# A change to a kernel

A Trainium2 kernel in raw Bass. Each change is traced through the code before it is run; then its result is given, and at the end why.

## The inputs

From the reference program:

~~~python
kernel_name = 'mk_pixart_seq_d1_seqx_r4_8f379d'
~~~

The reference program's inputs, by name, type and shape:

~~~text
x: float32 [8, 512, 256]
cond_1024: float32 [8, 256]
ctx_1024: float32 [8, 64, 256]
L0_xcond_ln_gamma: float32 [256]
L0_xcond_ln_beta: float32 [256]
L0_xcond_Wq: float32 [256, 256]
L0_xcond_Wk: float32 [256, 256]
L0_xcond_Wv: float32 [256, 256]
L0_xcond_router_W: float32 [768, 3]
L0_xcond_router_b: float32 [3]
L0_xcond_e_w1: float32 [3, 768, 512]
L0_xcond_e_b1: float32 [3, 512]
L0_xcond_e_w2: float32 [3, 512, 256]
L0_xcond_e_b2: float32 [3, 256]
L0_xcond_gate_w1: float32 [768, 256]
L0_xcond_gate_b1: float32 [256]
L0_xcond_gate_w2: float32 [256, 256]
L0_xcond_gate_b2: float32 [256]
L0_xcond_out_w: float32 [256, 256]
L0_xcond_out_b: float32 [256]
~~~

## The kernel

This version passes the check below. Parts that the changes do not touch are left out, as marked.

~~~python
from contextlib import ExitStack
import concourse.bass as bass
from concourse import mybir
F32 = mybir.dt.float32
F32R = mybir.dt.float32r
ALU = mybir.AluOpType
ACT = mybir.ActivationFunctionType
AX_X = mybir.AxisListType.X
PART = 128
LN_EPS = 1e-05
SPLIT_PASSES = ((0, 0), (0, 1), (1, 0))
HI, LO = 0, 1
def build(nc, x, cond, ctx, ln_gamma, ln_beta, Wq, Wk, Wv, router_W, router_b,
          e_w1, e_b1, e_w2, e_b2, gate_w1, gate_b1, gate_w2, gate_b2, out_w, out_b, out):
    B, T, H = x.shape
    NP = ctx.shape[1]
    E, _, R = e_w1.shape
    KC = H // PART
    NT = T // PART
    GB = H // PART
    EB = R // PART
    NB = GB + E * EB
    NCOL = NB * PART
    RP = 4
    TURN0 = 1
    NPAIR = B // 2
    STACK0 = 3
    assert 2 * NP == PART and B * NP == 512 and T == 512 and KC == 2
    FIRST = [0] + [GB + EB * e for e in range(E)]
    COUNT = [GB] + [EB] * E
    COLS = [slice(f * PART, (f + n) * PART) for f, n in zip(FIRST, COUNT)]
    NG = 1 + E
    GROUP_OF = [g for g in range(NG) for _ in range(COUNT[g])]
    FIRST_NORM = (2, 3)
    NORM_SLOTS = ((8, 13), (7, 9)) + (B - 2) * ((4, 9),)
    SUM_SLOTS = ((), (10, 12)) + (B - 2) * ((10, 12),)
    QUADS = 4
    QROWS = PART // QUADS
    assert QUADS * KC * QROWS == H
    LAG = 2
    SLOTS = B * NB
    EARLY = 2
    es = ExitStack()
    with es:
        def sb(name, shape, dt=F32):
            return es.enter_context(nc.sbuf_tensor(name, shape, dt))
        def sem(name):
            return es.enter_context(nc.semaphore(name))
        NJ = T // QROWS
        HRING = 3
        SC = NP + 2 * RP
        VGAP = 16
        VCOL = VGAP + NCOL
        ROUTER = slice(GB * PART, GB * PART + RP)
        VCOLS = [slice(0, ROUTER.stop)] + [slice(VGAP + c.start, VGAP + c.stop) for c in COLS[1:]]
        VDST = [COLS[0]] + VCOLS[1:]
        NROWS = NB + 4 * KC + E * KC + B * KC
        ident = sb("ident", [PART, PART])
        ones8 = sb("ones8", [8, PART])
        zb = sb("zb", [PART, NB, B])
        cols = sb("cols", [PART, NROWS])
        part_red = sb("part_red", [NP, 2, NJ])
        whole_red = sb("whole_red", [NP, 2, NJ])
        w1n = sb("w1n", [PART, 2, KC, NCOL], F32R)
        w2 = sb("w2", [PART, 2, E * EB, H], F32R)
        gw2 = sb("gw2", [PART, 2, GB, H], F32R)
        vw = sb("vw", [PART, 2, NCOL], F32R)
        nx = sb("nx", [PART, 2, 2, KC, T], F32R)
        h = sb("h", [PART, HRING, 2, T], F32R)
        wT = sb("wT", [PART, 2, T], F32R)
        hf = sb("hf", [PART, 2, T])
        nxf = sb("nxf", [PART, KC, T])
        xn = sb("xn", [PART, NT, H])
        xq = sb("xq", [PART, NJ, H // QUADS])
        quad = sb("quad", [PART, NJ, H // QUADS])
        soft = sb("soft", [NP, T])
        wfull = sb("wfull", [NP, T])
        p_bc12 = sb("p_bc12", [PART, E - 1, T])
        qk_pair = sb("qk_pair", [PART, KC, B - STACK0, 2, NP], F32R)
        qkr = sb("qkr", [PART, 2, KC, STACK0, SC], F32R)
        vr = sb("vr", [PART, SC], F32R)
        ve = sb("ve", [PART, NT])
        vw_pair = sb("vw_pair", [PART, 2, VCOL], F32R)
        xhat0 = quad[:, :, :].rearrange("p j c -> p (j c)").rearrange("p (t h) -> p t h", t=NT)
        quad_blocks = quad[:, :, :].rearrange("p j (k a) -> p k j a", k=KC)
        xq_blocks = xq[:, :, :].rearrange("p j (k a) -> p k j a", k=KC)
        warm = h[:, HRING - 1, LO, 0:2 * PART]
        nxf_blocks = nxf[:, :, :].rearrange("p k (j b) -> p k j b", b=QROWS)
        soft_blocks = soft[:, :].rearrange("p (j a) -> p j a", a=QROWS)
        logit_blocks = soft_blocks[0:QROWS, :, :]
        b2o = sb("b2o", [PART, KC, E])
        gb2_half = sb("gb2_half", [PART, KC])
        silu_of_one = sb("silu_of_one", [8, 1])
        rows = hf[0:NROWS, 0, 0:PART]
        RK = 3 * KC
        router_rows = hf[0:RK, 0, PART:PART + E * PART]
        gw2_raw = hf[:, 1, :].rearrange("p (k n) -> p k n", k=GB)
        C_B1, C_GAMMA, C_BETA = 0, NB, NB + KC
        C_B2 = C_BETA + KC
        C_COND = C_B2 + E * KC
        C_GB2 = C_COND + B * KC
        C_OUTB = C_GB2 + KC
        wr = sb("wr", [PART, 3 * KC, RP])
        rb_bc = sb("rb_bc", [8, E])
        lb = sb("lb", [8, RP])
        lb_diag = sb("lb_diag", [8, B, RP])
        lb_bc = sb("lb_bc", [PART, B, RP])
        stats = sb("stats", [PART, NT, 6])
        mv = sb("mv", [PART, NT, 2])
        rstd = sb("rstd", [PART, NT])
        minus_half = sb("minus_half", [PART, NT])
        red3 = sb("red3", [QROWS, 4, NJ])
        upper_red = red3[:, 0:2, :]
        lg = sb("lg", [QROWS, NJ, RP])
        lge = sb("lge", [QROWS, NJ, E])
        ph_pair = sb("ph_pair", [2 * QROWS, RP * NJ])
        ph, phT = ph_pair[0:QROWS, :], ph_pair[QROWS:2 * QROWS, :]
        ph_et = ph[:, 0:E * NJ].rearrange("p (e j) -> p j e", j=NJ)
        red_nx = sb("red_nx", [PART, E, NT])
        rg = sb("rg", [PART, KC, E - 1])
        CT = 32
        cond_cols = sb("cond_cols", [PART, KC, CT])
        betas = cond_cols[:, :, B:2 * B]
        z_rows = sb("z_rows", [PART, PART])
        lg_nx = sb("lg_nx", [QROWS, NJ, E])
        prod = nxf[:, :, :].rearrange("p k n -> p (k n)").rearrange("p (t i c) -> p t i c", t=NT, i=KC)
        xn_parts = xn[:, :, :].rearrange("p t (i c) -> p t i c", i=KC)
        rdiff_dram = nc.dram_tensor("rdiff_dram", [E - 1, H], F32, kind="Internal").ap()
        xhat_dram = nc.dram_tensor("xhat_dram", [T, H], F32, kind="Internal").ap()
        prob_dram = nc.dram_tensor("prob_dram", [RP, T], F32, kind="Internal").ap()
        WORK = 5120 + 8
        gap = sb("gap", [PART, 8])
        raw = ExitStack()
        w1v = raw.enter_context(nc.sbuf_tensor("w1v", [PART, KC, VCOL], F32))
        vT = raw.enter_context(nc.sbuf_tensor("vT", [PART, KC, B * NP], F32))
        STAGES = 3
        stage = raw.enter_context(nc.sbuf_tensor("stage", [PART, STAGES, KC, 512], F32))
        work = raw.enter_context(nc.sbuf_tensor("work", [PART, WORK], F32))
# ... lines 139 to 159 left out
        HI_STAGE = (None, 2, 0, 1)
        stage_hi = sb("stage_hi", [PART, STAGES, KC, 512], F32R)
        kept = sb("kept", [PART, 3584])
        VGATE = VCOLS[0].stop
        HIGHS = KC * VGATE + KC * (B * NP - PART)
# ... lines 165 to 168 left out
        VREST = KC * (B * NP - PART)
# ... lines 170 to 172 left out
        VSPLITS = ("w1v1", "w1v3", "w1v2", "w1v0", "vT")
        VSPLIT = {n: i + 1 for i, n in enumerate(VSPLITS)}
        bank = [es.enter_context(nc.psum_tensor(f"bank{i}", [PART, 512], F32)) for i in range(8)]
        GT_BANK = (4, 6)
        PAIR_BANK = (7, 7, 7, 7)
        FIRST_PAIR_BANK = (4, 3, 7, 7)
        B2_BANK = 6
        ZBIAS_BANK = (2, 5, 7, 7)
        ZB, AB, MB = (0, 1, 2), (3, 4, 5), (6, 7)
        LAST_BANKS = (AB[2], MB[1], AB[0], AB[1])
# ... lines 183 to 217 left out
        s_h = sem("s_h")
        s_hlo = sem("s_hlo")
        s_w2f = sem("s_w2f")
        s_w2 = sem("s_w2")
# ... lines 222 to 232 left out
        def stage_of(kind, g):
            u = staged.index((kind, g))
            transfers = sum(1 if k == "c" else QUADS for k, _ in staged[u % STAGES:u + 1:STAGES])
            return u % STAGES, (s_stage[u % STAGES], 16 * transfers)
        FIRST_PLAN = {0: ["b2o","ewT0"], 1: ["zt1"], 2: ["b2+","rm_+"], 3: ["owhi","fold0","owlo","ewt1","shi2"], 4: ["zb2","zc2","px_","ehi1","slo2+","elo1+","pr_"], 5: ["zt2","za2"], 6: ["rb","ewt2","fold1","split3","ehi2","elo2+"], 7: ["xt","vwp3"], 8: ["fold2","nx","vsplit1"], 9: ["zb3","zc3","sc+","vsplit3"], 10: ["zt3","za3","vsplit2"], 11: ["ex+", "wg"], 12: ["whi+"], 13: ["wlo+"]}
        SECOND_PLAN = {0: ["lg_+"], 1: ["px_+"], 2: ["pr_", "vsplit0"], 3: ["vsplit4"], 4: ["nx"], 6: ["vwp0", "sc+"], 7: ["vwp1+"], 8: ["ex", "wg"], 9: ["vwp2+"], 10: ["wlo"], 11: ["whi", "vwp3"], 12: ["lg+"], 13: ["pr"]}
        THIRD_PLAN = {0: ["px_"], 2: ["nx"], 3: ["rs"], 5: ["sc"], 7: ["wg"], 8: ["ex"], 9: ["wlo"], 10: ["whi"], 11: ["lg"],
                      12: ["pr"], 13: ["px"]}
        EVEN_PLAN = {2: ["nx"], 3: ["rs"], 5: ["sc"], 7: ["wg"], 8: ["ex"], 9: ["wlo"], 10: ["whi"], 11: ["lg"], 12: ["pr"],
                     13: ["px"]}
        ODD_PLAN = {2: ["nx"], 3: ["vwp0", "rs"], 4: ["vwp1+"], 5: ["sc"], 7: ["vwp2", "wg"], 8: ["ex"], 9: ["wlo"],
                    10: ["whi"], 11: ["lg", "vwp3"], 12: ["pr"], 13: ["px"]}
        PLANS = (FIRST_PLAN, SECOND_PLAN, THIRD_PLAN)
        PE_STEPS = ("sc", "lg", "vwp", "b2", "fold", "zb", "zt")
        def plan(engine, b, j, when):
# ... lines 248 to 250 left out
            for now in at.get(j, ()) if nxt < B else ():
# ... lines 252 to 294 left out
                else:
# ... lines 296 to 298 left out
                    steps += [(f, *args) for f in post.get(engine, []) if when == late]
            if when == "post" and engine == "act" and j == GB + LAG - 1:
                steps.append(("gate_tanh", b))
            if when == "post" and engine == "act" and j == GB + LAG + 1:
                steps.append(("gate_factor", b))
            sums = []
# ... lines 305 to 320 left out
        def run_plan(steps, engine, b, j, when):
            for name, *args in plan(engine, b, j, when):
                steps[name](*args)
        PREP = {n: i + 1 for i, n in enumerate(
            ("wkT", "wqT", "pT0", "gT0", "pT1", "gT1", "qk0", "cols", "qk1", "vT0", "vT1", "lb", "lb_bc"))}
        PV = {n: i + 1 for i, n in enumerate(("wkT", "pT0", "pT1", "cols", "qk0", "qk1", "lb", "lb_bc"))}
        PA = {n: i + 1 for i, n in enumerate(("wqT", "pT0", "gT0", "pT1", "gT1", "qk0", "qk1", "vT0", "vT1"))}
        def x_written(b):
            return (s_x1w, 16) if b == TURN0 else (s_xhw, 16 * (b - TURN0))
        def x_turned(b):
            return (s_x1r, 16 * QUADS) if b == TURN0 else (s_xhr, 16 * QUADS * (b - TURN0))
        def quad_rows(v):
            if len(v.shape) == 2:
                return v.rearrange("(q k a) n -> k q a n", k=KC, a=QROWS)
            return v.rearrange("(q k a) -> k q a", k=KC, a=QROWS)
        def quad_cols(m):
            return m.rearrange("p (q k a) -> p k q a", k=KC, a=QROWS)
# ... lines 338 to 344 left out
        ROW_LOADS = len(small) + 2
        def load_router(eng):
            eng.dma_start(router_rows[0:KC, :].rearrange("k (q c) -> k q c", q=QUADS),
                          router_W[0:H, :].rearrange("(q k a) e -> k q (a e)", k=KC, a=QROWS)).then_inc(s_rows, 16)
            eng.dma_start(router_rows[KC:RK, :], router_W[H:3 * H, :].rearrange("(k p) e -> k (p e)", p=PART))\
                .then_inc(s_rows, 16)
        def load_expert_bias(eng):
            src = e_b2.rearrange("e (q k a) -> k e q a", k=KC, a=QROWS)
            for k in range(KC):
                dst = rows[C_B2 + k * E:C_B2 + (k + 1) * E, :].rearrange("e (q a) -> e q a", a=QROWS)
                eng.dma_start(dst, src[k]).then_inc(s_eb2, 16)
        def load_rows(eng, name):
            first, src = small[name]
            dst = rows[first:first + src.shape[0], :]
            if len(src.shape) == 3:
                dst = dst.rearrange("k (q a) -> k q a", a=QROWS)
            eng.dma_start(dst, src).then_inc(s_rows, 16)
        def quad_view(tokens, q):
            cols = slice(q * (H // QUADS), (q + 1) * (H // QUADS))
            return tokens.rearrange("(j b) h -> b j h", b=QROWS)[:, :, cols]
        def half_tokens(m):
            return slice(m * NJ // KC, (m + 1) * NJ // KC)
        def quad_of(tile, q):
            return tile[q * QROWS:(q + 1) * QROWS, :, :]
# ... lines 369 to 385 left out
            def load_x(b):
                if 1 <= b <= TURN0:
                    sp.wait_ge(s_xhat, b)
                elif b > TURN0:
                    sp.wait_ge(*x_written(b - 1))
                if b > STACK0:
                    sp.wait_ge(s_rsum, (E - 1) * (b - STACK0))
                by_rows = "(p t) h -> p t h" if b < TURN0 else "(t p) h -> p t h"
                sp.dma_start(xn[:, :, :], x[b].rearrange(by_rows, p=PART)).then_inc(s_x, 16)
            def load_xq(b):
                if b >= 1:
                    sp.wait_ge(s_out, 16 * QUADS * b)
                for q in range(QUADS):
                    sp.dma_start(quad_of(xq, q), quad_view(x[b], q)).then_inc(s_xq, 16)
            def store_p(b):
                sp.wait_ge(s_ph, b + 1)
                if b >= 1:
                    sp.wait_ge(s_pbc, 32 * b)
                sp.dma_start(prob_dram.rearrange("e (j b) -> (e j) b", b=QROWS).rearrange("(g c) b -> c g b", c=QROWS),
                             phT[:, :].rearrange("c (g b) -> c g b", b=QROWS)).then_inc(s_pw, 16)
            def load_p(b):
                sp.wait_ge(s_pw, 16 * (b + 1))
                if b >= 1:
                    sp.wait_ge(s_comb, 2 * E * b)
                else:
                    sp.wait_ge(s_owq, KC)
                sp.dma_start(p_bc[0], prob_dram[0].partition_broadcast(PART)).then_inc(s_pbc, 16)
                sp.dma_start(p_bc12[:, :, :].rearrange("p e t -> p (e t)"),
                             prob_dram[1:E].rearrange("e t -> (e t)").partition_broadcast(PART)).then_inc(s_pbc, 16)
            def first_layer(g, part):
                w = gate_w1 if g == 0 else e_w1[g - 1]
                return w[part * H:(part + 1) * H, :]
            def square(w):
                return w.rearrange("(k p) n -> p k n", p=PART)
            def load_w1v(g):
                sp.dma_start(w1v[:, :, VDST[g]], square(first_layer(g, 1))).then_inc(s_w1v[g], 16)
# ... lines 422 to 493 left out
            def store(b):
                sp.wait_ge(s_o, KC * (b + 1))
                for q in range(QUADS):
                    sp.dma_start(quad_view(out[b], q), quad_of(xq, q)).then_inc(s_out, 16)
            def store_half(b, m):
                sp.wait_ge(s_o, KC * b + m + 1)
                for q in range(QUADS // 2):
                    sp.dma_start(quad_view(out[b], q)[:, half_tokens(m), :],
                                 quad_of(xq, q)[:, half_tokens(m), :]).then_inc(s_out, 16)
# ... lines 503 to 533 left out
        def h_tile(s, part):
            return h[:, s % HRING, part, :]
        last_w2 = nxf[:, 0, 0:H]
        @blk.tensor
        def _(pe):
            readers = {}
            def take(i, last_reader=None):
                if i in readers:
                    pe.wait_ge(*readers[i])
                readers[i] = last_reader
                return bank[i]
            def split_product(dst, pairs, first=True, last=True):
                n = len(pairs) * len(SPLIT_PASSES)
                i = 0
                for lhs, rhs in pairs:
                    for a, c in SPLIT_PASSES:
                        mm = pe.matmul(dst, lhs(a), rhs(c), start=first and i == 0, stop=last and i == n - 1)
                        i += 1
                return mm
            def x_transpose(b):
                pe.wait_ge(s_xhat, b + 1)
                for k in range(KC):
                    dst = take(MB[k], (s_nf, KC * b + k + 1))
                    for t in range(NT):
                        mm = pe.transpose(dst[:, t:NT * PART:NT], xhat0[:, t, k * PART:(k + 1) * PART], ident[:, :])
                mm.then_inc(s_xT, 1)
# ... lines 560 to 580 left out
            def logits(b):
                pe.wait_ge(s_wT, b + 1)
                pe.wait_ge(s_vr, 32 * (b + 1))
                pe.matmul(bank[MB[0]][0:SC, :], vr[:, :], wT[:, b % 2, :], start=b >= STACK0, stop=True,
                          skip_group_check=True).then_inc(s_lg, 1)
# ... lines 586 to 626 left out
            def anchor_product(g):
                i, arrived = stage_of("c", g)
                pe.wait_ge(*arrived)
                dst = take(ZBIAS_BANK[g], (s_zb, g + 1))
                for k in range(KC):
                    for c in range(COUNT[g]):
                        mm = pe.matmul(dst[c * CT:(c + 1) * CT, 0:PART], cond_cols[:, k, :],
                                       stage[:, i, k, c * PART:(c + 1) * PART], start=k == 0, stop=k == KC - 1,
                                       skip_group_check=True)
                mm.then_inc(s_zbc, 1)
            def anchor_turn(g):
                pe.wait_ge(s_zcp, g + 1)
                n = COUNT[g] * CT
                pe.transpose(bank[ZBIAS_BANK[g]][:, PART:PART + n], z_rows[0:n, :], ident[0:n, 0:n]).then_inc(s_zbt, 1)
            def b2_product():
                pe.wait_ge(s_owq, KC)
                pe.wait_ge(s_pv, PV["cols"])
                dst = take(B2_BANK, (s_b2o, 1))
                for m in range(KC):
                    for k in range(KC):
                        mm = pe.matmul(dst[:, m * E:(m + 1) * E], ow_raw[:, k, m * PART:(m + 1) * PART],
                                       cols[:, C_B2 + k * E:C_B2 + (k + 1) * E], start=k == 0, stop=k == KC - 1)
                mm.then_inc(s_b2p, 1)
# ... lines 650 to 652 left out
            def prep(name, mm):
                nonlocal done
                done += 1
                assert PREP[name] == done
                mm.then_inc(s_prep, 1)
            def product(name, i, reader, lhs, rhs, n=B * NP, m=PART):
                dst = take(i, reader)
                for k in range(KC):
                    mm = pe.matmul(dst[0:m, 0:n], lhs(k), rhs(k), start=k == 0, stop=k == KC - 1)
                prep(name, mm)
            def turn(name, i, reader, raw):
                dst = take(i, reader)
                for j in range(KC):
                    for k in range(KC):
                        mm = pe.transpose(dst[:, j * H + k:(j + 1) * H:KC], raw[:, k, j * PART:(j + 1) * PART], ident[:, :])
                prep(name, mm)
            def keep_busy(n):
                for _ in range(n):
                    pe.matmul(bank[7][:, 0:2 * PART], warm[:, 0:PART], warm, start=True, stop=True)
            pe.wait_ge(s_warm, 1)
            keep_busy(12)
            pe.wait_ge(s_pool0, 2)
            pe.wait_ge(s_wk, 16)
            turn("wkT", 0, (s_pv, PV["wkT"]), wk_raw)
            pe.wait_ge(s_wq, 16)
            turn("wqT", 1, (s_pa, PA["wqT"]), wq_raw)
            def context(n):
                pe.wait_ge(s_ctx[n], 16)
                for k in range(KC):
                    dst = take(2 + k, (s_pa, PA[f"pT{n}"]) if k else (s_pv, PV[f"pT{n}"]))
                    for t in range(2):
                        mm = pe.transpose(dst[:, t:2 * PART:2], ctx_raw[:, 2 * n + t, k * PART:(k + 1) * PART], ident[:, :])
                prep(f"pT{n}", mm)
            def weight_product(i):
                dst = take(GT_BANK[i], (s_pa, PA[f"gT{i}"]))
                for j in range(KC):
                    for k in range(KC):
                        mm = pe.matmul(dst[:, j * PART:(j + 1) * PART], wkT[:, k, j * PART:(j + 1) * PART],
                                       quad_cols(wqT[:, k, :])[:, i, :, :], start=k == 0, stop=k == KC - 1)
                prep(f"gT{i}", mm)
            keep_busy(2)
            context(0)
            pe.wait_ge(s_pv, PV["wkT"])
            pe.wait_ge(s_pa, PA["wqT"])
            weight_product(0)
            context(1)
            weight_product(1)
            def keys(i):
                product(f"qk{i}", i, (s_pv, PV[f"qk{i}"]),
                        lambda j: gT[:, j, i * PART:(i + 1) * PART], lambda j: pT[:, j, :])
            def values(j):
                product(f"vT{j}", 2 + j, (s_pa, PA[f"vT{j}"]), lambda k: wv_raw[:, k, j * PART:(j + 1) * PART],
                        lambda k: pT[:, k, :])
            pe.wait_ge(s_pv, PV["pT1"])
            pe.wait_ge(s_pa, PA["pT1"])
            keys(0)
            pe.wait_ge(s_rows, 16 * ROW_LOADS)
            pe.wait_ge(s_eb2, 16 * KC)
            dst = take(5, (s_pv, PV["cols"]))
            pe.transpose(dst[:, 0:NROWS], rows, ident[0:NROWS, 0:NROWS])
            for e in range(E):
                mm = pe.transpose(dst[:, NROWS + e * RK:NROWS + (e + 1) * RK], router_rows[:, e:E * PART:E],
                                  ident[0:RK, 0:RK])
            prep("cols", mm)
            pe.wait_ge(s_pa, PA["gT1"])
            keys(1)
            pe.wait_ge(s_wv, 16)
            values(0)
            x_transpose(0)
            values(1)
            pe.wait_ge(s_pv, PV["cols"])
            pe.wait_ge(s_betas, 1)
            dst = take(5, (s_pv, PV["lb"]))
            for k in range(KC):
                pe.matmul(dst[0:B, 0:RP], cond_cols[:, k, 0:B], wr[:, 2 * KC + k, :], start=k == 0, stop=False)
            for k in range(KC):
                mm = pe.matmul(dst[0:B, 0:RP], betas[:, k, :], wr[:, k, :], start=False, stop=k == KC - 1)
            prep("lb", mm)
            pe.wait_ge(s_pv, PV["qk1"])
            pe.wait_ge(s_pool0, 7)
            scores(0)
            anchor_product(0)
            pe.wait_ge(s_pv, PV["lb"])
            prep("lb_bc", pe.matmul(take(5, (s_pv, PV["lb_bc"]))[:, 0:B * RP], ones8[:, :],
                                    lb_diag[:, :, :].rearrange("p b c -> p (b c)"), start=True, stop=True))
            pe.wait_ge(s_pa, PA["vT1"])
            pair_product(0, 0)
            anchor_turn(0)
            pair_product(0, 1)
            def first_layer_nx(s):
                b, j = divmod(s, NB)
                g = GROUP_OF[j]
                if b == 0 and j == FIRST[g]:
                    pe.wait_ge(s_w1hi, g + 1)
                    pe.wait_ge(s_w1lo, g + 1)
                if j == 0:
                    pe.wait_ge(s_nlo, KC * (b + 1))
                    pe.wait_ge(s_nhi, KC * (b + 1))
                if s == SLOTS - 1:
                    pe.wait_ge(s_h, 2 * (s - 2))
                dst = (bank[ZB[s % 3]] if s >= 3 else take(ZB[s % 3]))[:, :]
                block = slice(j * PART, (j + 1) * PART)
                split_product(dst, [(lambda part, k=k: w1n[:, part, k, block],
                                     lambda part, k=k: nx[:, b % 2, part, k, :]) for k in range(KC)], last=False)
            def first_layer_evidence(s):
                b, j = divmod(s, NB)
                g = GROUP_OF[j]
                if j == 0:
                    pe.wait_ge(s_wT, b + 1)
                if j == FIRST[g]:
                    pe.wait_ge(s_dup[g], 32 * (b + 1))
                for part in (HI, LO):
                    mm = pe.matmul(bank[ZB[s % 3]][:, :], vw[:, part, j * PART:(j + 1) * PART],
                                   wT[:, b % 2, :], start=False, stop=part == LO)
                mm.then_inc(s_z, 1)
            def second_half(s, m):
                b, j = divmod(s, NB)
                g = GROUP_OF[j]
                c = j - FIRST[g]
                place = AB[(2 * (NG * b + g) + m) % 3]
                if c == 0:
                    take(place, (s_tg, 2 * b + m + 1) if g == 0 else (s_comb, 2 * (E * b + g - 1) + m + 1))
                half = slice(m * PART, (m + 1) * PART)
                for i, (w, a) in enumerate(SPLIT_PASSES):
                    lhs = gw2[:, w, c, half] if g == 0 else w2[:, w, j - GB, half]
                    mm = pe.matmul(bank[place][:, :], lhs, h_tile(s, a), start=c == 0 and i == 0,
                                   stop=c == COUNT[g] - 1 and i == 2)
                return mm
            def second_layer(s):
                b, j = divmod(s, NB)
                g = GROUP_OF[j]
                c = j - FIRST[g]
                pe.wait_ge(s_hlo, s + 1)
                if b == 0 and g == 0 and c == 0:
                    pe.wait_ge(s_gwhi, GB)
                    pe.wait_ge(s_gwlo, GB)
                if b == 0 and g > 0 and c % 2 == 0:
                    pe.wait_ge(s_flo, 2 * (g - 1) + c // 2 + 1)
                    pe.wait_ge(s_fhi, 2 * (g - 1) + c // 2 + 1)
                for m in range(KC):
                    mm = second_half(s, m)
                    if m == 0 and c == COUNT[g] - 1:
                        mm.then_inc(s_acc, 1)
                if c == COUNT[g] - 1:
                    mm.then_inc(s_acc, 1)
                else:
                    mm.then_inc(s_w2, 1)
            def last_group():
                for p, place in enumerate(LAST_BANKS):
                    m, i = divmod(p, 2)
                    half = slice(m * PART, (m + 1) * PART)
                    tokens = slice(i * T // 2, (i + 1) * T // 2)
                    o = take(place)[:, tokens]
                    for s in range(SLOTS - EB, SLOTS - 1):
                        pe.wait_ge(s_h, 2 * (s + 1))
                        for n, (w, a) in enumerate(((HI, HI), (LO, HI), (HI, LO))):
                            if a == LO:
                                pe.wait_ge(s_hlo, s + 1)
                            pe.matmul(o, w2[:, w, s - (B - 1) * NB - GB, half], h_tile(s, a)[:, tokens],
                                      start=s == SLOTS - EB and n == 0, stop=False)
                    pe.wait_ge(s_w2f, 1)
                    pe.wait_ge(s_h, 2 * SLOTS - 1)
                    pe.matmul(o, last_w2[:, half], hf[:, (SLOTS - 1) % 2, tokens], start=False, stop=True)\
                      .then_inc(s_acc, 1)
            first_layer_nx(0)
            first_layer_nx(1)
            anchor_product(1)
            pair_product(0, 2)
            for s in range(SLOTS + LAG):
                b, j = divmod(s, NB)
                if s < SLOTS:
                    if s == 0:
                        first_layer_evidence(s)
                        logits(0)
                    run_plan(steps, "pe", b, j, "pre")
                    if s >= EARLY:
                        first_layer_nx(s)
                    run_plan(steps, "pe", b, j, "mid")
                    if s > 0:
                        first_layer_evidence(s)
                if LAG <= s < SLOTS - EB + LAG:
                    second_layer(s - LAG)
            last_group()
        def h_free(eng, s):
            b, j = divmod(s, NB)
            g = GROUP_OF[j]
            if j == FIRST[g] + COUNT[g] - 1:
                eng.wait_ge(s_acc, 2 * (NG * b + g + 1))
            else:
                eng.wait_ge(s_w2, s + 1 - (NG * b + g))
        @blk.scalar
        def _(act):
# ... lines 845 to 847 left out
            def nx_hi(b):
                if b == 1:
                    act.wait_ge(s_fold, 2 * E)
                for k in range(KC):
                    act.wait_ge(s_nf, KC * b + k + 1)
                    if b >= 2 and k == 0:
                        act.wait_ge(s_z, NB * (b - 1))
                    act.copy(nx[:, b % 2, HI, k, :], nxf[:, k, :]).then_inc(s_nhi, 1)
            def score_low(b):
                act.wait_ge(s_sc, b + 1)
                act.wait_ge(s_wT, b)
                act.copy(wfull[:, :], bank[MB[0]][NP:2 * NP, :]).then_inc(s_sclow, 1)
            def exp(b):
                act.wait_ge(s_d, b + 1)
                act.activation(soft[:, :], soft[:, :], ACT.Exp, scale=H ** -0.5).then_inc(s_e, 1)
            def w_hi(b):
                act.wait_ge(s_wc, b + 1)
                if b >= 2:
                    act.wait_ge(s_z, NB * (b - 1))
                act.copy(wT[0:NP, b % 2, :], wfull[:, :]).then_inc(s_whi, 1)
            def exp_router(b):
                act.wait_ge(s_d3, b + 1)
                act.activation(lge[:, :, :], lg[:, :, 0:E], ACT.Exp).then_inc(s_e3, 1)
            def pair_hi(pair, g):
                act.wait_ge(s_vwp, NG * pair + g + 1)
                if pair >= 1:
                    act.wait_ge(s_dup[g], 32 * 2 * pair)
                    if g == 0:
                        act.wait_ge(s_vr, 32 * 2 * pair)
                src = bank[(PAIR_BANK if pair else FIRST_PAIR_BANK)[g]]
                act.copy(vw_pair[:, HI, VCOLS[g]], src[:, 0:VCOLS[g].stop - VCOLS[g].start]).then_inc(s_phi, 1)
            def out_hi():
                act.wait_ge(s_owq, KC)
                act.copy(ow[HI], ow_raw).then_inc(s_owhi, 1)
            def ew_hi(e):
                act.wait_ge(s_ewT, e + 1)
                act.copy(ew[HI], ewT).then_inc(s_ehi, 1)
            def fold_hi(e):
                for i in range(2):
                    act.wait_ge(s_fold, 2 * e + i + 1)
                    act.copy(w2[:, HI, e * EB + 2 * i:e * EB + 2 * i + 2, :].rearrange("p i h -> p (i h)"),
                             bank[MB[i]][:, :]).then_inc(s_fhi, 1)
            def gate_tanh(b):
                if b == 0:
                    act.wait_ge(s_b2o, 1)
                else:
                    act.wait_ge(s_base, KC * b)
                for m in range(KC):
                    u = 2 * NG * b + m
                    act.wait_ge(s_acc, u + 1)
                    act.activation(tg[:, m, :], bank[AB[u % 3]][:, :], ACT.Tanh, scale=0.5,
                                   bias=gb2_half[:, m:m + 1]).then_inc(s_tg, 1)
            def gate_factor(b):
                for m in range(KC):
                    act.wait_ge(s_tg, KC * b + m + 1)
                    act.activation(tg[:, m, :], tg[:, m, :], ACT.Copy, bias=1.0).then_inc(s_gate, 1)
            def w1_hi(g):
                i, arrived = stage_of("n", g)
                act.wait_ge(*arrived)
                act.copy(w1n[:, HI, :, COLS[g]], stage[:, i, :, 0:COUNT[g] * PART]).then_inc(s_w1hi, 1)
# ... lines 908 to 917 left out
            def z_copy(g):
                n = COUNT[g] * CT
                act.wait_ge(s_zbc, g + 1)
                if g >= 1:
                    act.wait_ge(s_zbt, g)
                act.copy(z_rows[0:n, :], bank[ZBIAS_BANK[g]][0:n, 0:PART]).then_inc(s_zcp, 1)
            def z_add(g):
                act.wait_ge(s_zbt, g + 1)
                z = bank[ZBIAS_BANK[g]][:, PART:PART + COUNT[g] * CT].rearrange("p (j c) -> p j c", c=CT)[:, :, 0:B]
                for c in range(COUNT[g]):
                    block = FIRST[g] + c
                    ins = act.activation(zb[:, block, :], z[:, c, :], ACT.Identity, bias=cols[:, C_B1 + block:C_B1 + block + 1])
                ins.then_inc(s_zb, 1)
# ... lines 931 to 933 left out
            def prep(name, dst, i):
                act.wait_ge(s_prep, PREP[name])
                act.copy(dst, bank[i][:, :]).then_inc(s_pa, 1)
            def keys_hi(i):
                act.wait_ge(s_prep, PREP[f"qk{i}"])
                src = bank[i][:, :].rearrange("p (b n) -> p b n", b=B)
                act.copy(qkr[:, HI, i, :, 0:NP], src[:, 0:STACK0, :])
                act.copy(qk_pair[:, i, :, HI, :], src[:, STACK0:, :]).then_inc(s_pa, 1)
            prep("wqT", wqT.rearrange("p k n -> p (k n)"), 1)
            def context_copy(n):
                act.wait_ge(s_prep, PREP[f"pT{n}"])
                act.copy(pT[:, 1, n * 2 * PART:(n + 1) * 2 * PART], bank[3][:, 0:2 * PART]).then_inc(s_pa, 1)
            def weight_copy(i):
                act.wait_ge(s_prep, PREP[f"gT{i}"])
                act.copy(gT[:, :, i * PART:(i + 1) * PART],
                         bank[GT_BANK[i]][:, 0:H].rearrange("p (j c) -> p j c", j=KC)).then_inc(s_pa, 1)
# ... lines 950 to 975 left out
            pair_hi(0, 2)
            for s in range(SLOTS):
                b, j = divmod(s, NB)
                run_plan(steps, "act", b, j, "pre")
# ... lines 980 to 987 left out
                act.activation(hf[:, s % 2, :], z, ACT.Silu, bias=zb[:, j, b:b + 1]).then_inc(s_h, 1)
                if HRING <= s < SLOTS - 1:
                    h_free(act, s - HRING)
                if s < SLOTS - 1:
                    act.activation(h_tile(s, HI), z, ACT.Silu, bias=zb[:, j, b:b + 1]).then_inc(s_h, 1)
                run_plan(steps, "act", b, j, "post")
# ... lines 994 to 999 left out
        def _(dve):
            chain = 0
            def link(ins):
                nonlocal chain
                chain += 1
                ins.then_inc(s_vc, 1)
                dve.wait_ge(s_vc, chain)
# ... lines 1007 to 1028 left out
            def affine(b, k, src):
                dve.tensor_scalar(nxf[:, k, :], src, cols[:, C_GAMMA + k:C_GAMMA + k + 1],
                                  cols[:, C_BETA + k:C_BETA + k + 1], ALU.mult, ALU.add).then_inc(s_nf, 1)
            def nx_full(b):
                dve.wait_ge(s_xT, b + 1)
                if b >= 1:
                    dve.wait_ge(s_nhi, KC * b)
                    dve.wait_ge(s_nlo, KC * b)
                for k in range(KC):
                    affine(b, k, bank[MB[k]][:, :])
            def x_turn(b):
                dve.wait_ge(*x_turned(b))
                dve.wait_ge(s_nhi, KC * b)
                dve.wait_ge(s_nlo, KC * b)
                dve.transpose(nxf_blocks, quad_blocks).then_inc(s_turn, 1)
                dve.wait_ge(s_turn, b - TURN0 + 1)
                for k in range(KC):
                    affine(b, k, nxf[:, k, :])
            def y_turn(b):
                dve.wait_ge(s_y, KC * (b + 1))
                dve.transpose(quad_blocks, acc_blocks).then_inc(s_yq, 1)
            def nx_lo(b):
                if b >= 2:
                    dve.wait_ge(s_z, NB * (b - 1))
                for k in range(KC):
                    dve.wait_ge(s_nhi, KC * b + k + 1)
                    dve.tensor_tensor(nx[:, b % 2, LO, k, :], nxf[:, k, :],
                                      nx[:, b % 2, HI, k, :].bitcast(F32), ALU.subtract).then_inc(s_nlo, 1)
            def over_last(v, n):
                return v.unsqueeze(2).broadcast_to([v.shape[0], NJ, n])
            def both_halves(kind, op):
                link(dve.tensor_copy(upper_red[:, kind, :], part_red[QROWS:NP, kind, :]))
                link(dve.tensor_tensor(whole_red[0:QROWS, kind, :], part_red[0:QROWS, kind, :], upper_red[:, kind, :], op))
# ... lines 1062 to 1074 left out
            def weights(b):
                dve.wait_ge(s_e, b + 1)
                link(dve.tensor_reduce(part_red[:, 1, :], soft_blocks, AX_X, ALU.add))
                both_halves(1, ALU.add)
                link(dve.reciprocal(whole_red[0:QROWS, 1, :], whole_red[0:QROWS, 1, :]))
                link(dve.tensor_copy(whole_red[QROWS:NP, 1, :], whole_red[0:QROWS, 1, :]))
                link(dve.tensor_tensor(soft_blocks, soft_blocks, over_last(whole_red[:, 1, :], QROWS), ALU.mult))
                dve.transpose(wfull[:, :], soft[:, :]).then_inc(s_wc, 1)
            def w_lo(b):
                if b >= 2:
                    dve.wait_ge(s_z, NB * (b - 1))
                dve.wait_ge(s_whi, b + 1)
                dve.tensor_tensor(wT[NP:PART, b % 2, :], wfull[:, :], wT[0:NP, b % 2, :].bitcast(F32),
                                  ALU.subtract).then_inc(s_wT, 1)
            def logit_turn(b):
                dve.wait_ge(s_lg, b + 1)
                dve.transpose(soft[0:QROWS, :], bank[MB[0]][NP:NP + QROWS, :]).then_inc(s_lgq, 1)
# ... lines 1092 to 1104 left out
            def router_rows():
                for k in range(KC):
                    ins = dve.tensor_scalar(rg[:, k, :], wr[:, k, 1:E], wr[:, k, 0:1],
                                            cols[:, C_GAMMA + k:C_GAMMA + k + 1], ALU.subtract, ALU.mult)
                ins.then_inc(s_rg, 1)
# ... lines 1110 to 1120 left out
            def router_shift(b):
                for q in range(QUADS):
                    rows = slice(q * QROWS, (q + 1) * QROWS)
                    ins = dve.tensor_tensor(lg_nx[:, q:NJ:QUADS, :], red_nx[rows, :, :].rearrange("p e t -> p t e"),
                                            lb_bc[rows, b, 0:E].unsqueeze(1).broadcast_to([QROWS, NT, E]), ALU.add)
                link(ins)
# ... lines 1127 to 1136 left out
            def pair_lo(pair, g):
                dve.wait_ge(s_phi, NG * pair + g + 1)
                src = bank[(PAIR_BANK if pair else FIRST_PAIR_BANK)[g]]
                dve.tensor_tensor(vw_pair[:, LO, VCOLS[g]], src[:, 0:VCOLS[g].stop - VCOLS[g].start],
                                  vw_pair[:, HI, VCOLS[g]].bitcast(F32), ALU.subtract).then_inc(s_plo, 1)
            def ew_turn(e):
                i, arrived = stage_of("w2", e)
                dve.wait_ge(*arrived)
                if e >= 1:
                    dve.wait_ge(s_fold, 2 * e)
                raw = stage[:, i, :, :].rearrange("p k n -> p (k n)").rearrange("p (j k b) -> p k j b", k=KC, b=QROWS)
                dve.transpose(ewT.rearrange("p k (j a) -> p k j a", a=QROWS), raw).then_inc(s_ewT, 1)
            def out_lo():
                dve.wait_ge(s_owhi, 1)
                dve.tensor_tensor(ow[LO], ow_raw, ow[HI].bitcast(F32), ALU.subtract).then_inc(s_owlo, 1)
            def ew_lo(e):
                dve.wait_ge(s_ehi, e)
                dve.tensor_tensor(ew[LO], ewT, ew[HI].bitcast(F32), ALU.subtract).then_inc(s_elo, 1)
            def fold_lo(e):
                for i in range(2):
                    dve.wait_ge(s_fhi, 2 * e + i + 1)
                    blocks = slice(e * EB + 2 * i, e * EB + 2 * i + 2)
                    dve.tensor_tensor(w2[:, LO, blocks, :].rearrange("p i h -> p (i h)"), bank[MB[i]][:, :],
                                      w2[:, HI, blocks, :].rearrange("p i h -> p (i h)").bitcast(F32),
                                      ALU.subtract).then_inc(s_flo, 1)
            def w1_lo(g):
                i, _ = stage_of("n", g)
                dve.wait_ge(s_w1hi, g + 1)
                dve.tensor_tensor(w1n[:, LO, :, COLS[g]], stage[:, i, :, 0:COUNT[g] * PART],
                                  w1n[:, HI, :, COLS[g]].bitcast(F32), ALU.subtract).then_inc(s_w1lo, 1)
            def z_bias(g):
                blocks = slice(FIRST[g], FIRST[g] + COUNT[g])
                dve.wait_ge(s_zbt, g + 1)
                z = bank[ZBIAS_BANK[g]][:, PART:PART + COUNT[g] * CT].rearrange("p (j c) -> p j c", c=CT)[:, :, 0:B]
                dve.tensor_tensor(zb[:, blocks, :], z,
                                  cols[:, C_B1 + FIRST[g]:C_B1 + FIRST[g] + COUNT[g]].unsqueeze(2)
                                  .broadcast_to([PART, COUNT[g], B]), ALU.add).then_inc(s_zb, 1)
            def b2_out():
                dve.tensor_scalar(gb2_half[:, :], cols[:, C_GB2:C_GB2 + KC], 0.5, None, ALU.mult)
                dve.wait_ge(s_b2p, 1)
                dve.tensor_tensor(b2o[:, :, :], bank[B2_BANK][:, 0:KC * E].rearrange("p (m e) -> p m e", e=E),
                                  cols[:, C_OUTB:C_OUTB + KC].unsqueeze(2).broadcast_to([PART, KC, E]),
                                  ALU.add).then_inc(s_b2o, 1)
            def v_lo(n):
                name = "vT" if n == NG else f"w1v{n}"
                dve.wait_ge(s_vhi, VSPLIT[name])
                if n == NG:
                    src, lo, hi = vT[:, :, PART:], vT_lo[:, :, PART:], vT_hi
                else:
                    dve.wait_ge(s_vwp, n + 1)
                    src, lo, hi = w1v[:, :, VCOLS[n]], w1v_lo[:, :, VCOLS[n]], w1v_hi[n]
                dve.tensor_tensor(lo, src, hi.bitcast(F32), ALU.subtract).then_inc(s_vlo, 1)
# ... lines 1189 to 1194 left out
            def prep(name, ins):
                nonlocal done
                done += 1
                assert PV[name] == done
                ins.then_inc(s_pv, 1)
            def prep_copy(name, dst, i, n=512):
                dve.wait_ge(s_prep, PREP[name])
                prep(name, dve.tensor_copy(dst, bank[i][:, 0:n]))
            def keys_lo(i):
                dve.wait_ge(s_pa, PA[f"qk{i}"])
                src = bank[i][:, :].rearrange("p (b n) -> p b n", b=B)
                dve.tensor_tensor(qkr[:, LO, i, :, 0:NP], src[:, 0:STACK0, :], qkr[:, HI, i, :, 0:NP].bitcast(F32), ALU.subtract)
                prep(f"qk{i}", dve.tensor_tensor(qk_pair[:, i, :, LO, :], src[:, STACK0:, :],
                                                 qk_pair[:, i, :, HI, :].bitcast(F32), ALU.subtract))
            def gate_lo():
                for k in range(GB):
                    dve.wait_ge(s_gwhi, k + 1)
                    hi, lo = (gw2[:, part, k, :].rearrange("p (m q a) -> p m q a", m=KC, a=QROWS) for part in (HI, LO))
                    dve.tensor_tensor(lo, quad_cols(gw2_raw[:, k, :]), hi.bitcast(F32), ALU.subtract)                       .then_inc(s_gwlo, 1)
# ... lines 1214 to 1251 left out
            w1_lo(1)
            logit_turn(0)
            pair_lo(0, 2)
            gate_lo()
            def expert(b, g, m, dst, weight):
                u = 2 * (NG * b + g) + m
                dve.wait_ge(s_acc, u + 1)
                dve.scalar_tensor_tensor(dst[:, m, :], bank[AB[u % 3]][:, :], b2o[:, m, g - 1:g], weight,
                                         ALU.add, ALU.mult).then_inc(s_comb, 1)
            def first_expert(b, m):
                if b == 0:
                    dve.wait_ge(s_b2o, 1)
                dve.wait_ge(s_pbc, 32 * (b + 1))
                expert(b, 1, m, acc, p_bc[0])
            def second_expert(b, m):
                if b == B - 1:
                    dve.wait_ge(s_tgq, m + 1)
                expert(b, 2, m, tmp, tg[:, m, :] if b == B - 1 else p_bc[1])
            def third_expert(b, m):
                dve.wait_ge(s_tgp, KC * b + m + 1)
                dve.wait_ge(s_pair, KC * b + m + 1)
                expert(b, E, m, tmp, tgp[m])
            def add_base(b):
                for m in range(KC):
                    dve.wait_ge(s_base, KC * b + m + 1)
                    dve.wait_ge(s_comb, 2 * (E * b + E - 1) + m + 1)
                    dve.tensor_tensor(acc[:, m, :], acc[:, m, :], tmp[:, m, :], ALU.add).then_inc(s_y, 1)
            def last_turn(src):
                link(dve.transpose(quad_blocks, src))
            def first_done():
                dve.wait_ge(s_base, KC * B)
                dve.wait_ge(s_o, KC * (B - 1))
                last_turn(acc_blocks)
            def second_done():
                dve.wait_ge(s_comb, 2 * (E * (B - 1) + 2))
                last_turn(tmp_blocks)
            def add_turned(m=None):
                dve.wait_ge(s_xq, 16 * QUADS * B)
                tokens = slice(0, NJ) if m is None else half_tokens(m)
                link(dve.tensor_tensor(xq[:, tokens, :], xq[:, tokens, :], quad[:, tokens, :], ALU.add))
            def last_expert():
                b = B - 1
                u = 2 * (NG * b + E)
                for p, place in enumerate(LAST_BANKS):
                    m, i = divmod(p, 2)
                    js = half_tokens(i)
                    tokens = slice(js.start * QROWS, js.stop * QROWS)
                    dve.wait_ge(s_tgp, KC * b + m + 1)
                    dve.wait_ge(s_acc, u + p + 1)
                    link(dve.scalar_tensor_tensor(acc[:, m, tokens], bank[place][:, tokens], b2o[:, m, E - 1:E],
                                                  tgp[m][:, tokens], ALU.add, ALU.mult))
                    link(dve.transpose(quad_blocks[:, m, js, :], acc_blocks[:, m, js, :]))
                    ins = dve.tensor_tensor(xq_blocks[:, m, js, :], xq_blocks[:, m, js, :], quad_blocks[:, m, js, :],
                                            ALU.add)
                    if m == 0:
                        link(ins)
                    else:
                        ins.then_inc(s_o, 1)
            for s in range(SLOTS + LAG):
                b, j = divmod(s, NB)
                if s < SLOTS:
                    run_plan(steps, "dve", b, j, "pre")
                if s >= LAG:
                    b2, j2 = divmod(s - LAG, NB)
                    g = GROUP_OF[j2]
                    group_done = j2 == FIRST[g] + COUNT[g] - 1
                    for m in range(KC if group_done else 0):
                        if g == 1:
                            first_expert(b2, m)
                        if g == 2:
                            second_expert(b2, m)
                        if g == 3 and b2 < B - 1:
                            third_expert(b2, m)
                if s < SLOTS:
                    run_plan(steps, "dve", b, j, "mid")
                if s < SLOTS - 1:
                    dve.wait_ge(s_h, 2 * (s + 1))
                    if s >= HRING:
                        h_free(dve, s - HRING)
                    dve.tensor_tensor(h_tile(s, LO), hf[:, s % 2, :], h_tile(s, HI).bitcast(F32),
                                      ALU.subtract).then_inc(s_hlo, 1)
                if s >= LAG:
                    if group_done and g == 3 and b2 < B - 1:
                        add_base(b2)
                    if group_done and g == 3 and b2 == B - 1:
                        last_expert()
                if s == SLOTS - NB + 3:
                    dve.wait_ge(s_nhi, KC * B)
                    dve.tensor_tensor(last_w2, w2[:, HI, E * EB - 1, :].bitcast(F32), w2[:, LO, E * EB - 1, :].bitcast(F32),
                                      ALU.add).then_inc(s_w2f, 1)
                if s == SLOTS - 5:
                    first_done()
                if s == SLOTS - 4:
                    add_turned()
                if s == SLOTS - 3:
                    second_done()
                if s in (SLOTS - 2, SLOTS - 1):
                    add_turned(s - SLOTS + 2)
                if s < SLOTS:
                    run_plan(steps, "dve", b, j, "post")
        @blk.gpsimd
        def _(pool):
            def reciprocal_std(b):
                pool.wait_ge(s_ve, b + 1)
                if b >= 1:
                    pool.wait_ge(s_xhat, b)
                pool.tensor_tensor(rstd[:, :], ve[:, :], minus_half[:, :], ALU.pow).then_inc(s_rstd, 1)
            def residual(b):
                pool.wait_ge(s_yq, b + 1)
                pool.wait_ge(s_xq, 16 * QUADS * (b + 1))
                for m in range(KC):
                    tokens = half_tokens(m)
                    pool.tensor_tensor(xq[:, tokens, :], xq[:, tokens, :], quad[:, tokens, :], ALU.add)\
                        .then_inc(s_o, 1)
            def gate_third(b):
                pool.wait_ge(s_gate, KC * (b + 1))
                pool.wait_ge(s_pbc, 32 * (b + 1))
                pool.wait_ge(s_comb, 2 * (E * b + 1))
                for m in range(KC):
                    pool.tensor_tensor(tgp[m], tg[:, m, :], p_bc[E - 1], ALU.mult).then_inc(s_tgp, 1)
            def gated_pair(b):
                for m in range(KC):
                    pool.wait_ge(s_comb, 2 * (E * b + 1) + m + 1)
                    pool.tensor_tensor(acc[:, m, :], acc[:, m, :], tmp[:, m, :], ALU.add).then_inc(s_pair, 1)
                    pool.wait_ge(s_pair, KC * b + m + 1)
                    pool.tensor_tensor(acc[:, m, :], acc[:, m, :], tg[:, m, :], ALU.mult).then_inc(s_base, 1)
            def gated_last(b):
                for m in range(KC):
                    pool.tensor_tensor(acc[:, m, :], acc[:, m, :], tg[:, m, :], ALU.mult).then_inc(s_base, 1)
                for m in range(KC):
                    pool.wait_ge(s_base, KC * b + m + 1)
                    pool.tensor_tensor(tg[:, m, :], tg[:, m, :], p_bc[1], ALU.mult).then_inc(s_tgq, 1)
            def router_out():
                pool.wait_ge(s_rg, 1)
                for e in range(E - 1):
                    rows = rdiff_dram[e].rearrange("(q k a) -> q a k", q=QUADS, a=QROWS)
                    for q in range(QUADS):
                        pool.dma_start(rows[q], rg[q * QROWS:(q + 1) * QROWS, :, e],
                                       allow_slow_non_contiguous=True).then_inc(s_rgw, 16)
            def router_in():
                pool.wait_ge(s_vwp, NG)
                pool.wait_ge(s_fold, 2 * E)
                pool.wait_ge(s_rgw, 16 * (E - 1) * QUADS)
                for e in range(E - 1):
                    pool.dma_start(rdiff[e], rdiff_dram[e].partition_broadcast(PART).rearrange("p (i c) -> p i c", i=KC))\
                        .then_inc(s_rload, 16)
            pool.memset(minus_half[:, :], -0.5)
            pool.memset(ident[:, :], 0.0).then_inc(s_pool0, 1)
            pool.wait_ge(s_pool0, 1)
            pool.affine_select(out=ident[:, :], in_=ident[:, :], compare_op=ALU.not_equal, fill=1.0, base=0,
                               pattern=[[-1, PART]], channel_multiplier=1).then_inc(s_pool0, 1)
            pool.memset(wr[:, :, :], 0.0).then_inc(s_pool0, 1)
            pool.wait_ge(s_pool0, 3)
            load_expert_bias(pool)
            pool.dma_start(rb_bc[:, :], router_b.partition_broadcast(8)).then_inc(s_wr, 16)
            reciprocal_std(0)
            pool.wait_ge(s_pv, PV["cols"])
            pool.tensor_copy(w1v[:, :, ROUTER], wr[:, KC:2 * KC, :]).then_inc(s_pool0, 1)
            wr_nx = wr[:, 0:KC, :].unsqueeze(2).broadcast_to([PART, KC, STACK0, RP])
            router = slice(NP, NP + RP)
            pool.tensor_copy(qkr[:, HI, :, :, router], wr_nx).then_inc(s_pool0, 1)
            pool.memset(qkr[:, :, :, :, NP + RP:SC].rearrange("p a k b c -> p (a k b) c").bitcast(F32), 0.0)\
                .then_inc(s_pool0, 1)
            pool.wait_ge(s_pool0, 6)
            pool.tensor_tensor(qkr[:, LO, :, :, router], wr_nx, qkr[:, HI, :, :, router].bitcast(F32),
                               ALU.subtract).then_inc(s_pool0, 1)
            pool.wait_ge(s_pv, PV["qk1"])
            pool.dma_start(gw2_raw, gate_w2.rearrange("(k p) n -> p k n", p=PART)).then_inc(s_gw2, 16)
            pool.wait_ge(s_prep, PREP["vT1"])
            for k in range(KC):
                pool.dma_start(ow_in[:, k, :], quad_rows(out_w)[k]).then_inc(s_ow, 16)
            pool.wait_ge(s_ow, 16 * KC)
            pool.wait_ge(s_prep, PREP["wqT"])
            for k in range(KC):
                pool.tensor_copy(ow_raw[:, k, :].rearrange("p (m q a) -> p m q a", m=KC, a=QROWS),
                                 quad_cols(ow_in[:, k, :])).then_inc(s_owq, 1)
            reciprocal_std(1)
            turn_x(pool, 1)
            router_out()
            for b in range(B):
                if b >= 1:
                    residual(b - 1)
                if b <= 1:
                    gate_third(b)
                if b + 2 < B:
                    reciprocal_std(b + 2)
                if b >= 2:
                    gate_third(b)
# ... lines 1440 to 1446 left out
_INS = ["x", "cond_1024", "ctx_1024", "L0_xcond_ln_gamma", "L0_xcond_ln_beta", "L0_xcond_Wq", "L0_xcond_Wk",
# ... lines 1448 to 1450 left out
def kernel(**inputs):
# ... lines 1452 to 1457 left out
    for name in _INS:
        a = _np.ascontiguousarray(inputs[name])
        arrays[f"in_{name}_dram"] = a
        args.append(nc.dram_tensor(f"in_{name}_dram", a.shape, _mybir.dt.from_np(a.dtype), kind="ExternalInput").ap())
    shape = tuple(inputs["x"].shape)
    args.append(nc.dram_tensor("out_0_dram", shape, _mybir.dt.float32, kind="ExternalOutput").ap())
# ... lines 1464 to 1467 left out
~~~

## The check

Each version is built for the chip and then run in the instruction-level simulator with its race detector on. The run must end, and the outputs must be finite and agree with the reference within bounds. A version can fail by a data race, a semaphore race, a deadlock, NaN or inf, wrong values, a read of memory that it has not written, or a refusal by the build. The simulator fills memory that was never written with NaN and refuses most reads of bytes that still belong to an earlier tile.

## Change 1, to the kernel above

~~~diff
--- before.py
+++ after.py
@@ -37,7 +37,7 @@
     QUADS = 4
     QROWS = PART // QUADS
     assert QUADS * KC * QROWS == H
-    LAG = 2
+    LAG = 3
     SLOTS = B * NB
     EARLY = 2
     es = ExitStack()
@@ -748,7 +748,7 @@
                 if j == 0:
                     pe.wait_ge(s_nlo, KC * (b + 1))
                     pe.wait_ge(s_nhi, KC * (b + 1))
-                if s == SLOTS - 1:
+                if s >= 3:
                     pe.wait_ge(s_h, 2 * (s - 2))
                 dst = (bank[ZB[s % 3]] if s >= 3 else take(ZB[s % 3]))[:, :]
                 block = slice(j * PART, (j + 1) * PART)
@@ -1339,14 +1339,14 @@
                     dve.wait_ge(s_nhi, KC * B)
                     dve.tensor_tensor(last_w2, w2[:, HI, E * EB - 1, :].bitcast(F32), w2[:, LO, E * EB - 1, :].bitcast(F32),
                                       ALU.add).then_inc(s_w2f, 1)
-                if s == SLOTS - 5:
+                if s == SLOTS - 4:
                     first_done()
-                if s == SLOTS - 4:
+                if s == SLOTS - 3:
                     add_turned()
-                if s == SLOTS - 3:
+                if s == SLOTS - 2:
                     second_done()
-                if s in (SLOTS - 2, SLOTS - 1):
-                    add_turned(s - SLOTS + 2)
+                if s in (SLOTS - 1, SLOTS):
+                    add_turned(s - SLOTS + 1)
                 if s < SLOTS:
                     run_plan(steps, "dve", b, j, "post")
         @blk.gpsimd
~~~

### Trace

1. The hunks, in order.
 - Hunk 1: `LAG = 3`. It moves `second_layer(s - LAG)` on PE, the expert steps on DVE, `gate_tanh` and `gate_factor` on ACT, and the loop ends `SLOTS + LAG`. It touches h, the AB banks, s_w2, s_acc, s_comb and s_tg.
 - Hunk 2: `first_layer_nx` waits `s_h >= 2 * (s - 2)` for every s >= 3, guarding the ZB banks 0, 1, 2.
 - Hunk 3: `first_done`, `add_turned()`, `second_done` and the two half adds come one slot later. It touches quad, xq, acc and tmp.

2. Sizes: the plans run j = 0..13, so NB = 14, GB = 2, EB = 4, E = 3, NG = 4. No allocation grows.

3. Is a ZB bank overwritten while ACT still reads it? ACT reads z twice per slot, each Silu raising s_h, so 2 per slot.
 - With LAG 2, the PE passed `s_hlo >= s - 2` in `second_layer(s - 3)` before `first_layer_nx(s)`, and DVE had waited s_h = 2(s-2) for that.
 - With LAG 3 the preceding call is `second_layer(s - 4)`, which proves only slot s-4.
 - Slot 3 now waits s_h 2 (slot 0), slot 50 waits 96 (slots 0..47), and the last slot waits 2(SLOTS-3). Each is exactly the slot that used the same bank. `pe.wait_ge(s_h, 2 * (s - 2))` closes this.

4. Can that wait stop the PE? At s = 3 it needs ACT slot 0, whose z was finished by `first_layer_evidence(0)`. In general ACT slot s-3 needs evidence(s-3) and, through `h_free(act, s-6)`, second_layer(s-6); the PE issued both earlier.

5. Does HRING = 3 suffice for LAG = 3? ACT at slot s writes hf, then `h_free(act, s - 3)` wants second_layer(s-3).
 - At s = 3 that is s_w2 >= 1, from second_layer(0), issued in PE iteration 3 after evidence(3). It needs `s_hlo >= 1`, which DVE iteration 0 gives.
 - At s = 4 the target is slot 1, last of the gate: s_acc >= 2, raised in PE iteration 4.
 - The PE does not need h of slot s before that point, so no cycle arises. DVE's LO write has the same `h_free`.

6. The gate: `j == GB + LAG - 1` is 4, `GB + LAG + 1` is 6. second_layer(1) runs in PE iteration 4, after z(4). ACT's post step at 4 therefore meets s_acc 1 and 2. Group 1 begins at PE iteration 5; its m = 1 take reuses u = 0's bank and waits s_tg 1, raised by that post step.

7. The experts: groups 1, 2, 3 end at j = 5, 9, 13, so DVE consumes them at 8, 12 and next batch's 2. The next group's take waits s_comb from the previous DVE iteration, which stands before that iteration's h_lo and needs only s_acc already raised. `load_p(b)` needs `s_comb >= 6b`, reached at batch b's slot 2, before `first_expert` at slot 8.

8. Pool order: `gate_third(1)` waits s_comb 8, given at DVE batch 1 slot 8; only then comes `reciprocal_std(3)`. NORM_SLOTS[1] is (7, 9). If its second entry consumes rstd, slot 9 still follows slot 8. In batch 0 the pair is (8, 13) and first_expert is at slot 8, also earlier than 13.

9. `y_turn(b)` waits `s_y` = KC(b+1), which DVE itself raises in `add_base` at slot 2 of the next batch, formerly slot 1. Its placement in `plan` is left out, as are normalise and router_sum. A place ahead of add_base in slot 2 would block DVE, but no printed line shows one.

10. The end: second_layer now runs to slot SLOTS-5 in iteration SLOTS-2; `last_group` follows the loop.
 - Slots SLOTS-4, -3, -2 occupy the three ring entries, and SLOTS-1 uses hf.
 - ACT slot SLOTS-2 waits s_acc for group 2, raised in PE iteration SLOTS-2. `last_group` adds four, matching `u + p + 1`.

11. DVE's tail: first_expert of the last batch is at SLOTS-6, before `first_done` at SLOTS-4. second_expert is at SLOTS-2, and `second_done` stands later in that same iteration, so its s_comb wait is met. The `add_turned` arguments are 0 at SLOTS-1 and 1 at SLOTS. `last_expert` runs at SLOTS+2, inside the range to SLOTS+3. The `link` waits order quad, acc and xq.

12. Is the PSUM rule kept? The Trainium skill's PSUM page requires guarding by bank and quadrant; PE writes of ZB and AB are guarded by steps 3, 6 and 7.

13. Weighed: the riskiest access is the start=True write of ZB[s % 3] after ACT's read, closed by hunk 2's widened wait. The remaining doubt is a fixed-slot step in the omitted plan lines. The forecast is a pass.

Verdict before the run: it passes the check (chance of passing: 72 in 100).

### Result

The version passed the check. It also gave the right result on a Trainium2 chip.

## Why change 1 passed

A near version failed with a data race:

~~~text
PsumBankConflict: PSUM bank conflict (core 0): PE WRITE(bank0) and the earlier Activation READ(bank0) both use PSUM bank 0, partitions 0-31, and nothing orders them: the earlier instruction is Activation instruction #82 and engine PE is only synchronized with Activation instructions through #80.
Prior Instruction I-2969 : ACT Activation wait:S[s_w2]>=5 out=[dt.float32r@h_set:[[3072, 128], [1, 512]]] in=[dt.float32@bank0_set:[[512, 128], [1, 512]], dt.float32@zb_set+72:[[112, 128], [1, 1]], 1, 0] func=ActivationFunctionType.Silu  update:S[s_h]++1
[cut]
~~~

From that version to this one:

~~~diff
--- before.py
+++ after.py
@@ -749,5 +749,5 @@
                     pe.wait_ge(s_nlo, KC * (b + 1))
                     pe.wait_ge(s_nhi, KC * (b + 1))
-                if s == SLOTS - 1:
+                if s >= 3:
                     pe.wait_ge(s_h, 2 * (s - 2))
                 dst = (bank[ZB[s % 3]] if s >= 3 else take(ZB[s % 3]))[:, :]
@@ -1340,12 +1340,12 @@
                     dve.tensor_tensor(last_w2, w2[:, HI, E * EB - 1, :].bitcast(F32), w2[:, LO, E * EB - 1, :].bitcast(F32),
                                       ALU.add).then_inc(s_w2f, 1)
-                if s == SLOTS - 5:
+                if s == SLOTS - 4:
                     first_done()
-                if s == SLOTS - 4:
+                if s == SLOTS - 3:
                     add_turned()
-                if s == SLOTS - 3:
+                if s == SLOTS - 2:
                     second_done()
-                if s in (SLOTS - 2, SLOTS - 1):
-                    add_turned(s - SLOTS + 2)
+                if s in (SLOTS - 1, SLOTS):
+                    add_turned(s - SLOTS + 1)
                 if s < SLOTS:
                     run_plan(steps, "dve", b, j, "post")
~~~

The place most easily broken is PE's rewrite of a `ZB` bank while ACT still reads it. `first_layer_nx(s)` starts afresh in `bank[ZB[s % 3]]`, last read at slot s-3. With `LAG = 2`, `second_layer(s - 3)` had already waited `s_hlo >= s - 2`, and DVE raises that only after waiting for both Silus of slot s-3. With `LAG = 3` the preceding call is `second_layer(s - 4)`, one slot short.

The near version kept the wait only at `s == SLOTS - 1`. Its message fits: `zb_set+72` with B = 8 is block 9 of batch 0, and `S[s_w2]>=5` is `h_free(act, 6)`. So the read is slot 9's second Silu, which raises s_h to 20. The PE write is likely `first_layer_nx(12)`, the next user of bank 0; `second_layer(8)` proves only s_h 18. The passing line `if s >= 3:` makes it wait `2 * (12 - 2)` = 20, exactly that Silu.

The deciding rule is in the message and the PSUM skill page: two engines must not touch one bank and quadrant unordered. The chip run of the passing version was correct; no chip run of the near version is shown.

The trace in hindsight. One clause of step 7 is false: the expert steps that raise s_comb do not need "only s_acc", since `first_expert` also waits `s_pbc` (and `s_b2o` in batch 0), `third_expert` waits `s_tgp` and `s_pair`, and `second_expert` waits `s_tgq` in the last batch. The pass shows that these waits are met. Step 3 decided it: it names the lost cover of `second_layer(s - 3)`, and its counts recount correctly (slot 50 waits 96, covering slots 0..47). Steps 4 and 5 rightly show that the added wait and the three-slot ring make no cycle. Steps 8 and 9 rested partly on left-out lines (normalise, plan) and said so; the pass settles that neither blocks this version. Step 3 leaves out that with `LAG = 2` the last slot had no such `second_layer` call, which is why the passing kernel had its `SLOTS - 1` wait.

To carry over. When a consumer stage is moved one slot later, recount which PSUM bank reuses were ordered only through that stage's waits, and check that an explicit wait reaches the last reader of the same bank.
